# A change to a kernel

A Trainium2 kernel in raw Bass. Each change is traced through the code before it is run; then its result is given, and at the end why.

## The inputs

From the reference program:

~~~python
kernel_name = 'mk_flamingo_gated_d4_seqx_r4_7b1bfe'
~~~

The reference program's inputs, by name, type and shape:

~~~text
x: float32 [4, 512, 256]
ctx_1024: float32 [4, 512, 256]
mask_BxS2_if1: int32 [4, 512]
mask_BxS2_bk0: bool [4, 512]
g_xattn: float32 [4]
g_ffn: float32 [4]
L0_xattn_Wq: float32 [256, 256]
L0_xattn_bq: float32 [256]
L0_xattn_Wk: float32 [256, 256]
L0_xattn_bk: float32 [256]
L0_xattn_Wv: float32 [256, 256]
L0_xattn_bv: float32 [256]
L0_xattn_Wo: float32 [256, 256]
L0_xattn_bo: float32 [256]
L0_ffn_gate_w: float32 [64, 256]
L0_ffn_w_gate: float32 [64, 192, 256]
L0_ffn_w_up: float32 [64, 192, 256]
L0_ffn_w_down: float32 [64, 256, 192]
L1_xattn_igate_w: float32 [4, 768]
L1_xattn_igate_b: float32 [4]
L1_xattn_fgate_w: float32 [4, 768]
L1_xattn_fgate_b: float32 [4]
L1_xattn_out_w: float32 [256]
L1_ffn_w_router: float32 [256]
L1_ffn_W1: float32 [256, 1024]
L1_ffn_b1: float32 [1024]
L1_ffn_W2: float32 [1024, 256]
L1_ffn_b2: float32 [256]
L2_xattn_ln_g: float32 [256]
L2_xattn_ln_b: float32 [256]
L2_xattn_cln_g: float32 [256]
L2_xattn_cln_b: float32 [256]
L2_xattn_Wq: float32 [256, 1024]
L2_xattn_Wkv: float32 [256, 128]
L2_xattn_Wo: float32 [1024, 256]
L2_xattn_Wff1: float32 [256, 2048]
L2_xattn_Wff2: float32 [1024, 256]
L2_ffn_Wp1: float32 [256, 128]
L2_ffn_bp1: float32 [128]
L2_ffn_Wp2: float32 [128, 8]
L2_ffn_bp2: float32 [8]
L2_ffn_W1: float32 [8, 256, 512]
L2_ffn_b1: float32 [8, 512]
L2_ffn_W2: float32 [8, 512, 256]
L2_ffn_b2: float32 [8, 256]
L2_ffn_Wo: float32 [256, 256]
L2_ffn_bo: float32 [256]
L3_xattn_g1: float32 [256]
L3_xattn_b1: float32 [256]
L3_xattn_g2: float32 [256]
L3_xattn_b2: float32 [256]
L3_xattn_Wq: float32 [256, 1024]
L3_xattn_Wkv: float32 [256, 2048]
L3_xattn_Wout: float32 [1024, 256]
L3_ffn_weight: float32 [256, 256]
L3_ffn_bias: float32 [256]
~~~

## The kernel

This version passes the check below. Parts that the changes do not touch are left out, as marked.

~~~python
from contextlib import ExitStack, contextmanager
import concourse.bass as bass
import numpy as np
from concourse import mybir
F32 = mybir.dt.float32
BF16 = mybir.dt.bfloat16
I32 = mybir.dt.int32
U32 = mybir.dt.uint32
ALU = mybir.AluOpType
ACT = mybir.ActivationFunctionType
AX = mybir.AxisListType
P = 128
B, S, D = 4, 512, 256
NT = S // P
DC = D // P
# ... lines 16 to 25 left out
H1, DH1 = 4, 64
# ... lines 27 to 52 left out
        last = nc.vector.bn_stats(s6[:, t, :], src[:, t, :])
# ... lines 54 to 58 left out
        last = nc.vector.bn_aggr(mv[:, t, :], s6[:, t, :])
# ... lines 60 to 83 left out
        last = nc.vector.tensor_scalar(dst[:, t, :], src[:, t, :], mv[:, t, 0:1], rstd[:, t:t + 1],
                                       subtract, mult)
# ... lines 86 to 89 left out
    for last in layernorm_steps(*args, **kwargs):
# ... lines 91 to 99 left out
        last = nc.vector.tensor_scalar(src[:, t, :], src[:, t, :], amax[:, t:t + 1], ROUND, mult, add)
# ... lines 101 to 134 left out
        before, need, count = {}, [0], 0
# ... lines 136 to 144 left out
        before, need, _ = plan(background)
# ... lines 146 to 195 left out
        before, _, _ = plan(background)
# ... lines 197 to 275 left out
        for last in gen:
# ... lines 277 to 279 left out
def run_jobs(jobs, ready, kept):
    def tensor(pe):
        for n, job in enumerate(j for j in jobs if j[0] is not None):
# ... lines 283 to 301 left out
def program(nc, a, out):
    ctx = ExitStack()
    with ctx:
# ... lines 305 to 341 left out
        ctxT = keep("ctxT", [P, DC, S])
# ... lines 343 to 389 left out
def layer0(nc, a, allocate, every, zeroed, G):
    ps, ident, upper, ones, keyrow = G["ps"], G["ident"], G["upper"], G["ones"], G["keyrow"]
    gates, bo0, slot8, weight8 = G["gates"], G["bo0"], G["slot8"], G["weight8"]
    xb, xn, xnT, ctxT, stats, tmp = G["xb"], G["xn"], G["xnT"], G["ctxT"], G["stats"], G["tmp"]
# ... lines 394 to 396 left out
    with ExitStack() as ctx:
# ... lines 398 to 428 left out
        before = keep("before", [P, NT + 1, E])
# ... lines 430 to 484 left out
        def load(sp, b):
            sp.dma_start(ctxT[:, :, :], a["ctxT"][b]).then_inc(ctxT_in, 16)
# ... lines 487 to 494 left out
        def attend_tensor(pe, background={}):
            def prep(i, dst, pairs):
                if i >= 4:
                    pe.wait_ge(prep_kept, i - 3)
                for n, (l, r) in enumerate(pairs):
# ... lines 500 to 502 left out
            for i in range(DC):
                prep(i, ps[:, 2 + i % 4, :], [(wk[:, c, i * P:(i + 1) * P], ctxT[:, c, :]) for c in range(DC)])
            for t in range(NT):
                i = DC + t
                prep(i, ps[:, 2 + i % 4, :], [(ctxT[:, c, t * P:(t + 1) * P], wv[:, c, :]) for c in range(DC)])
# ... lines 508 to 710 left out
def experts(nc, a, sem, G):
# ... lines 712 to 716 left out
    with ExitStack() as ctx:
# ... lines 718 to 746 left out
        with nc.Block() as block:
# ... lines 748 to 793 left out
            def _(pe):
# ... lines 795 to 813 left out
                def down(r, i, first=False):
# ... lines 815 to 818 left out
                    elif not first:
# ... lines 820 to 825 left out
                def step(r, first=False, second=False, final=False):
                    for i in range(RING):
                        if i < RING - 1:
                            turn(r, i + 1)
                        elif not final:
# ... lines 831 to 834 left out
                        elif not first:
# ... lines 836 to 838 left out
                        elif not first:
# ... lines 840 to 858 left out
            def _(act):
                def keep_turned(r, i):
                    act.wait_ge(turned[i], r + 1)
                    nc.scalar.activation(xgT[i][:, :, :], ps[:, i % 2, 0:D].rearrange("p (c s) -> p c s", c=DC),
                                         ACT.Copy).then_inc(xgT_ready[i], 1)
                def keep_hidden(r, i):
                    act.wait_ge(h_turned[i], r + 1)
                    nc.scalar.activation(hT[i][:, :, :], ps[0:IH, 6 + i % 2, 0:2 * P].rearrange("p (j s) -> p j s", j=2),
                                         ACT.Copy).then_inc(hT_ready[i], 1)
                def step(r, first=False, final=False):
                    for i in range(RING):
                        if i < RING - 1:
                            keep_turned(r, i + 1)
                        elif not final:
                            keep_turned(r + 1, 0)
                        act.wait_ge(gu_ready[i], r + 1)
                        nc.scalar.activation(h[i][:, :], ps[:, 2 + i % 2, 0:INTER], ACT.Silu).then_inc(silu_ready[i], 1)
                        if i >= 1:
                            keep_hidden(r, i - 1)
                        elif not first:
                            keep_hidden(r - 1, RING - 1)
                keep_turned(0, 0)
                step(0, first=True)
                with act.Fori(1, N - 1) as r:
                    step(r)
                step(N - 1, final=True)
                keep_hidden(N - 1, RING - 1)
            @block.vector
            def _(v):
                def hidden(r, i):
                    v.wait_ge(silu_ready[i], r + 1)
                    nc.vector.tensor_tensor(h[i][:, :], h[i][:, :], ps[:, 2 + i % 2, INTER:2 * INTER], mult).then_inc(h_ready[i], 1)
                def rows(r, i, first=False):
                    v.wait_ge(y_ready[i], r + 1)
                    if not first:
                        v.wait_ge(y_out[i], 16 * r)
                    nc.vector.tensor_copy(y[i][:, :], ps[:, 4 + i % 2, 0:D]).then_inc(y_kept[i], 1)
                def step(r, first=False, second=False):
                    for i in range(RING):
                        hidden(r, i)
                        if i >= 2:
                            rows(r, i - 2, first)
                        elif not first:
                            rows(r - 1, i + RING - 2, second)
                link = Chain(v, w3_order)
                v.wait_ge(shared_in, 16 * (1 + len(shared1)))
                for last in quantise(nc, link, w3[:, :, :], 2, w3_s[:, 0:2], w3_s[:, 2:4]):
                    pass
                link(last)
                for o in range(2):
                    last = nc.vector.tensor_scalar(w3_d[:, o, :], ident, w3_s[:, 2 + o:3 + o], None, mult)
                last.then_inc(w3_ready, 1)
                v.wait_ge(w3_turned, 1)
                nc.vector.tensor_copy(wq3[:, :, :], ps[:, 6, :].rearrange("p (c o) -> p c o", c=DC)).then_inc(w3_kept, 1)
                nc.vector.tensor_copy(scale3[:, :], ps[:, 7, 0:D]).then_inc(w3_kept, 1)
                step(0, first=True)
                step(1, second=True)
                with v.Fori(2, N) as r:
                    step(r)
                for i in (RING - 2, RING - 1):
                    rows(N - 1, i)
def layer1_weights(nc, scope):
    def keep(name, shape):
        return scope.enter_context(nc.sbuf_tensor(name, shape, F32))
    return [(keep("gw1", [P, 6, 36]), "L1_gw"),
            (keep("gb1", [36, 1]), "L1_gb"),
            (keep("minus1", [H1, H1, P]), "minus1"),
            (keep("wr1", [P, DC, P]), "L1_wr"),
            (keep("w11", [P, DC, F1]), "L1_w1"),
            (keep("b11", [P, FC1]), "L1_b1"),
            (keep("w21", [P, FC1, D]), "L1_w2"),
            (keep("earlier", [P, 7 * P]), "earlier")]
def side_by_side(*parts):
    places = [next(p) for p in parts]
    while any(p is not None for p in places):
        n = min((p, n) for n, p in enumerate(places) if p is not None)[1]
        places[n] = next(parts[n], None)
def layer1(nc, a, allocate, every, zeroed, G):
    ps, ident, gates, slot8, weight8 = (G[k] for k in ("ps", "ident", "gates", "slot8", "weight8"))
    x_d, y_d, outw1, b21 = (G[k] for k in ("x_d", "y_d", "outw1", "b21"))
# ... lines 939 to 944 stand in the diff
            return allocate(name, ctx)
        def keep(name, shape, dt=F32):
            return ctx.enter_context(nc.sbuf_tensor(name, shape, dt))
        def both(name, shape, dt=F32):
            return [keep(f"{name}_{u}", shape, dt) for u in range(PAIR)]
        def sems(name):
            return [sem(f"{name}_{u}") for u in range(PAIR)]
        gw1, gb1, minus1, wr1, w11, b11, w21, earlier = (t for t, _ in G["shared1"])
        xbs = [G["xb"], keep("xb_1", [P, NT, D])]
        xns = [G["xn"], keep("xn_1", [P, NT, D])]
        xnTs = [G["xnT"], keep("xnT_1", [P, DC, S])]
        ctxTs = [G["ctxT"], keep("ctxT_1", [P, DC, S])]
        tmps = [G["tmp"], keep("tmp_1", [P, 2, D])]
        statss = [G["stats"], tuple(keep(f"{n}_1", shape) for n, shape in (
            ("s6", [P, 16, 6]), ("mv", [P, 16, 2]), ("rstd", [P, 16]), ("var", [P, 16]), ("half", [P, 16])))]
        ctxbs = both("ctxb1", [P, NT, D])
        idx8s, w8s = both("idx8", [P, NT * TOPK], U32), both("w8b", [P, NT, TOPK])
        qHs = both("qH1", [P, H1, S])
        works = both("work1", [P, 8 * S])
        yg = both("yg1", [P, TOPK, D])
        yaccs = both("yacc1", [P, NT, D])
        eTs = both("eT1", [P, 4, S])
        vaugs = both("vaug1", [P, NT, H1, 66])
        rowss = both("rows1", [36, 4 * S + 4])
        stacks = both("stack1", [36, S])
        gTs, ens = both("gT1", [P, NT, 36]), both("en1", [P, NT, H1])
        hbs = both("hb1", [P, NT, H1, DH1])
        hns = [e[:, 0:2, :].rearrange("p a (b h d) -> p (a b) h d", b=2, h=H1) for e in eTs]
        smalls = both("small1", [P, 32])
        TILES = PAIR * NT
        y_in = [allocate(f"y_in_{i}") for i in range(2)]
        since = len(every)
        idx_ready, summed, sum_order = sem("B_idx_ready"), sem("B_summed"), sem("B_sum_order")
        names = ("x_in", "ctx_in", "order", "xn_ready", "turned", "xnT_ready",
                 "gates_ready", "gsb_ready", "f_ready", "abs_ready", "softplus", "stack_ready", "stackT_ready", "gT_ready",
                 "en_ready", "gb_ready", "d_ready", "dmask_ready", "qk_ready", "c_ready", "h_ready", "n_ready", "h_kept",
                 "score_ready", "col_ready", "sig_ready", "hid_ready", "hid_kept", "out_ready", "out_kept", "x_ready", "x_out")
        Ls = [{n: sem(f"B{u}_{n}") for n in names} for u in range(PAIR)]
        def take_indices(first_batch):
            for u in range(PAIR):
                nc.gpsimd.tensor_copy(idx8s[u][:, :], slot8[:, bass.ds((first_batch + u) * NT, NT), :].rearrange("p t k -> p (t k)"))\
                    .then_inc(idx_ready, 1)
            nc.gpsimd.wait_ge(idx_ready, PAIR)
        def gather(j, ks=range(TOPK)):
            t, u = divmod(j, PAIR)
            if j >= 2 and ks[0] == 0:
                nc.gpsimd.wait_ge(summed, j - 1)
            for k in ks:
                nc.gpsimd.indirect_dma_start(yg[j % 2][:, k, :], None, y_d[:, :],
                                             bass.IndirectOffsetOnAxis(idx8s[u][:, t * TOPK + k:t * TOPK + k + 1], 0),
                                             bounds_check=SLOTS - 1, oob_is_err=False).then_inc(y_in[j % 2], 16)
        def take_weights(link, first_batch):
            for u in range(PAIR):
                last = nc.vector.tensor_copy(w8s[u][:, :, :], weight8[:, bass.ds((first_batch + u) * NT, NT), :])
            link(last)
        def add_up(link, j, passes):
            t, u = divmod(j, PAIR)
            o = yaccs[u][:, t, :]
            nc.vector.wait_ge(y_in[j % 2], passes * (TILES // 2 * TOPK * 16) + (j // 2 + 1) * TOPK * 16)
            link(nc.vector.tensor_scalar(o, yg[j % 2][:, 0, :], w8s[u][:, t, 0:1], None, mult))
            for k in range(1, TOPK):
                last = nc.vector.scalar_tensor_tensor(out=o, in0=yg[j % 2][:, k, :], scalar=w8s[u][:, t, k:k + 1], in1=o,
                                                      op0=mult, op1=add)
                if k < TOPK - 1:
                    link(last)
            last.then_inc(summed, 1)
        with zeroed(since), nc.Block() as block:
            @block.gpsimd
            def _(pool):
                take_indices(0)
                for j in range(TILES):
                    gather(j)
            @block.vector
            def _(v):
                link = Chain(v, sum_order)
                for u in range(PAIR):
                    for h in range(H1):
                        o = 64 * (1 - h % 2)
                        nc.vector.memset(qHs[u][o:o + 64, h, :], 0.0)
                    nc.vector.memset(stacks[u][:, :], 0.0)
                    nc.vector.memset(vaugs[u][:, :, :, 64:65], 1.0)
                take_weights(link, 0)
                for j in range(TILES):
                    add_up(link, j, 0)
        with nc.Fori(0, B // PAIR) as pair, zeroed(since), nc.Block() as block:
            @block.sync
            def _(sp):
                for u in range(PAIR):
                    b, L = pair * PAIR + u, Ls[u]
                    sp.dma_start(xbs[u][:, :, :], x_d[b]).then_inc(L["x_in"], 16)
                    sp.dma_start(ctxbs[u][:, :, :], a["ctx"][b]).then_inc(L["ctx_in"], 16)
                    sp.dma_start(ctxTs[u][:, :, :], a["ctxT"][b]).then_inc(L["ctx_in"], 16)
                for u in range(PAIR):
                    sp.wait_ge(Ls[u]["x_ready"], 1)
                    sp.dma_start(x_d[pair * PAIR + u], xbs[u][:, :, :]).then_inc(Ls[u]["x_out"], 16)
                for u in range(PAIR):
                    sp.wait_ge(Ls[u]["x_out"], 16)
            @block.gpsimd
            def _(pool):
                def part(u):
                    for n in range(H1 * NT):
                        yield u * (LAG + 0.05) + MLSTM + n + 0.3
                        pool.wait_ge(Ls[u]["d_ready"], n + 1)
                        d = eTs[u][:, n % 4, n % NT * P:(n % NT + 1) * P]
                        nc.gpsimd.affine_select(out=d, in_=d, pattern=[[1, P]], compare_op=ALU.is_ge, fill=0.0, base=0,
                                                channel_multiplier=-1).then_inc(Ls[u]["dmask_ready"], 1)
                def next_rows():
                    yield 0
                    take_indices(pair * PAIR + PAIR)
# ... lines 1054 to 1060 stand in the diff
            @block.tensor
            def _(pe):
                def part(u):
                    late, after = u * LAG, u * LAG_MIX
                    L, xn, xnT, ctxT, qH, eT, vaug = Ls[u], xns[u], xnTs[u], ctxTs[u], qHs[u], eTs[u], vaugs[u]
                    bank = [ps[:, 4 * u + i, :] for i in range(4)]
                    cT = works[u][:, :].rearrange("p (i c s) -> p i c s", i=2, c=NT)
                    wide = works[u][:, :].rearrange("p (f s) -> p f s", f=FC1)
                    G_r = rowss[u][0:H1, 3 * S + 2:4 * S + 2]
                    def turn(k):
                        pe.wait_ge(L["xn_ready"], k + 1)
                        for c in range(DC):
# ... lines 1073 to 1087 stand in the diff
                    for t in range(NT):
                        last = nc.tensor.transpose(bank[3][:, t * 36:(t + 1) * 36], stacks[u][:, t * P:(t + 1) * P], ident[0:36, 0:36])
                    last.then_inc(L["stackT_ready"], 1)
                    yield late + u * 0.05 + MLSTM
                    pe.wait_ge(L["gT_ready"], 1)
                    def product(h):
                        pe.wait_ge(L["c_ready"], NT * (h + 1))
                        if h:
                            pe.wait_ge(L["h_kept"], h)
                        for st in range(NT):
                            for tc in range(st + 1):
                                last = nc.tensor.matmul(bank[2][:, st * 65:(st + 1) * 65], cT[:, h % 2, tc, st * P:(st + 1) * P],
                                                        vaug[:, tc, h, 0:65], start=tc == 0, stop=tc == st)
                        last.then_inc(L["h_ready"], 1)
                    for h in range(H1):
                        yield late + u * 0.05 + MLSTM + NT * h
                        if h:
                            pe.wait_ge(L["d_ready"], NT * h)
                        nc.tensor.matmul(bank[3], minus1[:, h, :], G_r, start=True, stop=True).then_inc(L["gb_ready"], 1)
                        for tc in range(NT):
                            n = h * NT + tc
                            yield late + u * 0.05 + MLSTM + n + 0.1
                            if n >= 2:
                                pe.wait_ge(L["c_ready"], n - 1)
                            nc.tensor.matmul(bank[n % 2][:, tc * P:S], ctxT[:, h // 2, tc * P:(tc + 1) * P], qH[:, h, tc * P:S],
                                             start=True, stop=True).then_inc(L["qk_ready"], 1)
                            if h and tc == PRODUCT:
                                yield late + u * 0.05 + MLSTM + n + 0.15
                                product(h - 1)
                    yield late + u * 0.05 + MLSTM + H1 * NT + 0.2
                    product(H1 - 1)
                    yield after + MIX
                    turn(1)
                    yield after + MIX + 0.4
                    pe.wait_ge(L["h_kept"], H1)
                    pe.wait_ge(L["xnT_ready"], 6)
                    for c in range(DC):
                        last = nc.tensor.matmul(bank[2], wr1[:, c, :], xnT[:, c, :], start=c == 0, stop=c == DC - 1)
                    last.then_inc(L["score_ready"], 1)
                    for f in range(FC1):
                        yield after + MIX + 1 + f / 2
                        if f >= 2:
                            pe.wait_ge(L["hid_kept"], f - 1)
                        for c in range(DC):
                            last = nc.tensor.matmul(bank[f % 2], w11[:, c, f * P:(f + 1) * P], xnT[:, c, :],
                                                    start=c == 0, stop=c == DC - 1)
                        last.then_inc(L["hid_ready"], 1)
                    yield after + MIX + 5
                    pe.wait_ge(L["hid_kept"], FC1)
                    pe.wait_ge(L["col_ready"], 1)
                    for t in range(NT):
                        if t >= 2:
                            yield after + MIX + 5 + t
                            pe.wait_ge(L["out_kept"], t - 1)
                        for f in range(FC1):
                            last = nc.tensor.matmul(bank[2 + t % 2][:, 0:D], wide[:, f, t * P:(t + 1) * P], w21[:, f, :],
                                                    start=f == 0, stop=f == FC1 - 1)
                        last.then_inc(L["out_ready"], 1)
                side_by_side(part(0), part(1))
            @block.scalar
            def _(act):
                def part(u):
                    late, after = u * LAG, u * LAG_MIX
                    L, xnT, qH, eT, hb = Ls[u], xnTs[u], qHs[u], eTs[u], hbs[u]
                    bank = [ps[:, 4 * u + i, :] for i in range(4)]
                    wide = works[u][:, :].rearrange("p (f s) -> p f s", f=FC1)
                    gsb, f_r, a_r = rowss[u][0:36, 0:S], rowss[u][0:H1, S:2 * S], rowss[u][0:H1, 2 * S:3 * S]
                    gT = gTs[u]
                    yield late + TURN + 0.2
                    for c in range(DC):
                        act.wait_ge(L["turned"], c + 1)
                        for s in range(2):
                            r = slice(64 * s, 64 * s + 64)
                            nc.scalar.activation(qH[r, 2 * c + s, :], bank[c][r, :], ACT.Copy).then_inc(L["xnT_ready"], 1)
                    yield late + GATES + 0.4
                    act.wait_ge(L["gsb_ready"], 1)
                    nc.scalar.activation(f_r, gsb[32:36, :], ACT.Copy).then_inc(L["f_ready"], 1)
                    yield late + GATES + 0.8
                    act.wait_ge(L["abs_ready"], 1)
                    nc.scalar.activation(a_r, a_r, ACT.Exp, scale=-1.0).then_inc(L["softplus"], 1)
                    yield late + GATES + 1
                    act.wait_ge(L["softplus"], 1)
                    nc.scalar.activation(a_r, a_r, ACT.Ln, bias=1.0).then_inc(L["softplus"], 1)
                    yield late + GATES + 2
                    act.wait_ge(L["gT_ready"], 1)
                    nc.scalar.activation(ens[u][:, :, :], gT[:, :, 32:36], ACT.Exp, scale=-1.0).then_inc(L["en_ready"], 1)
                    def keep_head(h):
                        act.wait_ge(L["n_ready"], h + 1)
                        n4 = smalls[u][:, 4 * (h % 2):4 * (h % 2) + 4]
                        for t in range(NT):
                            last = nc.scalar.activation(hb[:, t, h, :], bank[2][:, t * 65:t * 65 + 64], ACT.Copy, scale=n4[:, t:t + 1])
                        last.then_inc(L["h_kept"], 1)
                    for n in range(H1 * NT):
                        h, tc = divmod(n, NT)
                        yield late + u * 0.05 + MLSTM + n + 0.2
# ... lines 1183 to 1185 left out
                        nc.scalar.activation(eT[:, n % 4, tc * P:S], bank[3][:, tc * P:S], ACT.Exp, bias=gT[:, tc, h:h + 1])\
                            .then_inc(L["d_ready"], 1)
                        if h and tc == KEEP_HEAD:
                            yield late + u * 0.05 + MLSTM + n + 0.7
                            keep_head(h - 1)
                    yield late + u * 0.05 + MLSTM + H1 * NT + 0.6
                    keep_head(H1 - 1)
                    yield after + MIX + 0.2
                    for c in range(DC):
                        act.wait_ge(L["turned"], DC + c + 1)
                        nc.scalar.activation(xnT[:, c, :], bank[c], ACT.Copy).then_inc(L["xnT_ready"], 1)
# ... lines 1197 to 1199 left out
                    for f in range(FC1):
                        yield after + MIX + 1.2 + f / 2
                        act.wait_ge(L["hid_ready"], f + 1)
                        nc.scalar.activation(wide[:, f, :], bank[f % 2], ACT.Gelu_apprx_tanh, bias=b11[:, f:f + 1])\
# ... lines 1204 to 1206 left out
            def _(v):
                def part(u):
                    late, after = u * LAG, u * LAG_MIX
                    L, xb, xn, tmp, stats = Ls[u], xbs[u], xns[u], tmps[u], statss[u]
                    qH, eT, vaug, hb, hn, en, gT, small = qHs[u], eTs[u], vaugs[u], hbs[u], hns[u], ens[u], gTs[u], smalls[u]
                    bank = [ps[:, 4 * u + i, :] for i in range(4)]
                    cT = works[u][:, :].rearrange("p (i c s) -> p i c s", i=2, c=NT)
                    rows, stack = rowss[u], stacks[u]
                    gsb, f_r, a_r = rows[0:36, 0:S], rows[0:H1, S:2 * S], rows[0:H1, 2 * S:3 * S]
                    G_r = rows[0:H1, 3 * S + 2:4 * S + 2]
                    cs_r = eT[0:H1, 0:2, :].rearrange("p a b -> p (a b)")[:, 0:S + 1]
# ... lines 1218 to 1226 left out
                    for n, last in enumerate(layernorm_steps(nc, link, xb, xn, stats)):
                        yield late + 0.1 + n / 4 + u * 0
                    last.then_inc(L["xn_ready"], 1)
                    v.wait_ge(L["ctx_in"], 32)
                    nc.vector.tensor_copy(vaug[:, :, :, 0:64], ctxbs[u][:, :, :].rearrange("p c (h d) -> p c h d", h=H1))
                    yield late + GATES + 0.2
                    v.wait_ge(L["gates_ready"], 1)
                    nc.vector.tensor_scalar(gsb, bank[2][0:36, :], gb1[:, 0:1], None, add).then_inc(L["gsb_ready"], 1)
                    yield late + GATES + 0.6
                    v.wait_ge(L["f_ready"], 1)
                    nc.vector.scalar_tensor_tensor(out=a_r, in0=f_r, scalar=-1.0, in1=f_r, op0=mult, op1=ALU.max).then_inc(L["abs_ready"], 1)
                    yield late + GATES + 1.4
# ... lines 1239 to 1242 left out
                    link(nc.vector.tensor_tensor(stack[0:H1, :], gsb[0:H1, :], cs_r[:, 0:S], subtract))
                    link(nc.vector.tensor_tensor_scan(G_r, stack[0:H1, :], stack[0:H1, :], -FMAX, ALU.max, ALU.max))
                    nc.vector.tensor_tensor(stack[32:36, :], cs_r[:, 1:S + 1], G_r, add).then_inc(L["stack_ready"], 1)
                    yield late + GATES + 1.8
                    v.wait_ge(L["stackT_ready"], 1)
                    nc.vector.tensor_copy(gT[:, :, :], bank[3][:, 0:NT * 36].rearrange("p (t k) -> p t k", t=NT)).then_inc(L["gT_ready"], 1)
                    def normaliser(h):
                        o = bank[2][:, 0:NT * 65].rearrange("p (t d) -> p t d", t=NT)
                        n4 = small[:, 4 * (h % 2):4 * (h % 2) + 4]
                        v.wait_ge(L["h_ready"], h + 1)
                        v.wait_ge(L["en_ready"], 1)
                        link(nc.vector.tensor_tensor(n4, o[:, :, 64], en[:, :, h], ALU.max))
                        link(nc.vector.scalar_tensor_tensor(out=n4, in0=o[:, :, 64], scalar=-1.0, in1=n4, op0=mult, op1=ALU.max))
                        link(nc.vector.tensor_scalar(n4, n4, 1e-8, None, add))
                        nc.vector.reciprocal(n4, n4).then_inc(L["n_ready"], 1)
                    for n in range(H1 * NT):
                        h, tc = divmod(n, NT)
                        yield late + u * 0.05 + MLSTM + n + 0.5
                        v.wait_ge(L["qk_ready"], n + 1)
                        v.wait_ge(L["dmask_ready"], n + 1)
                        if h >= 2:
                            v.wait_ge(L["h_ready"], h - 1)
                        nc.vector.scalar_tensor_tensor(out=cT[:, h % 2, tc, tc * P:S], in0=bank[n % 2][:, tc * P:S], scalar=DH1 ** -0.5,
                                                       in1=eT[:, n % 4, tc * P:S], op0=mult, op1=mult).then_inc(L["c_ready"], 1)
                        if tc == KEEP_HEAD and h:
                            yield late + u * 0.05 + MLSTM + n + 0.6
                            normaliser(h - 1)
                    yield late + u * 0.05 + MLSTM + H1 * NT + 0.4
                    normaliser(H1 - 1)
                    yield after + NORM
                    v.wait_ge(L["h_kept"], H1)
                    groups = [h.rearrange("p t h d -> p (t h) d") for h in (hb, hn)]
                    for n, last in enumerate(layernorm_steps(nc, link, *groups, stats, NT * H1)):
                        yield after + NORM + n / 4
                    link(last)
                    link(nc.vector.tensor_scalar(tmp[:, 1, :], outw1, 1.0, gates[:, 1:2], add, mult))
                    hrow = hn.rearrange("p t h d -> p t (h d)")
                    for t in range(NT):
                        last = nc.vector.tensor_tensor(hrow[:, t, :], hrow[:, t, :], tmp[:, 1, :], mult)
                    link(last)
                    link(nc.vector.tensor_tensor(xb[:, :, :], xb[:, :, :], hrow, add))
                    for n, last in enumerate(layernorm_steps(nc, link, xb, xn, stats)):
                        yield after + (NORM + MIX) / 2 + 0.25 * n
                    last.then_inc(L["xn_ready"], 1)
                    srow, one_row, sjunk = eT[:, 0, :], eT[:, 1, :], eT[:, 2, :]
                    col, c1, c2, sig = small[:, 8:12], small[:, 12:16], small[:, 16:20], small[:, 20:24]
                    yield after + MIX + 0.6
                    link(nc.vector.memset(one_row, 1.0))
                    v.wait_ge(L["score_ready"], 1)
                    link(nc.vector.tensor_copy(srow, bank[2]))
                    for t in range(NT):
                        last = nc.vector.tensor_tensor_reduce(out=sjunk[:, t * P:(t + 1) * P], in0=srow[:, t * P:(t + 1) * P], in1=ident, scale=1.0,
                                                              scalar=0.0, op0=mult, op1=add, accum_out=col[:, t:t + 1])
                    last.then_inc(L["col_ready"], 1)
                    v.wait_ge(L["col_ready"], 1)
                    for t in range(NT):
                        yield after + MIX + 1 + t
                        link(nc.vector.scalar_tensor_tensor(out=sjunk, in0=srow, scalar=col[:, t:t + 1], in1=one_row,
                                                            op0=ALU.is_gt, op1=mult, accum_out=c1[:, t:t + 1]))
                        last = nc.vector.scalar_tensor_tensor(out=sjunk, in0=srow, scalar=col[:, t:t + 1],
                                                              in1=earlier[:, 3 * P - t * P:3 * P - t * P + S], op0=ALU.is_equal,
                                                              op1=mult, accum_out=c2[:, t:t + 1])
                        link(last)
                    yield after + MIX + 5
                    link(nc.vector.tensor_tensor(c1, c1, c2, add))
                    v.wait_ge(L["sig_ready"], 1)
                    link(nc.vector.tensor_scalar(sig, sig, 1.0, None, add))
                    link(nc.vector.reciprocal(sig, sig))
                    link(nc.vector.scalar_tensor_tensor(out=sig, in0=c1, scalar=float(KEEP), in1=sig, op0=ALU.is_lt, op1=mult))
                    for t in range(NT):
                        yield after + MIX + 5.5 + t
                        v.wait_ge(L["out_ready"], t + 1)
                        o = tmp[:, t % 2, :]
                        nc.vector.tensor_tensor(o, bank[2 + t % 2][:, 0:D], b21, add).then_inc(L["out_kept"], 1)
                        v.wait_ge(L["out_kept"], t + 1)
                        link(nc.vector.scalar_tensor_tensor(out=o, in0=o, scalar=sig[:, t:t + 1], in1=xn[:, t, :], op0=mult, op1=add))
                        last = nc.vector.scalar_tensor_tensor(out=xb[:, t, :], in0=o, scalar=gates[:, 5:6], in1=xb[:, t, :],
                                                              op0=mult, op1=add)
                    last.then_inc(L["x_ready"], 1)
                def next_sums():
                    link = Chain(v, sum_order)
# ... lines 1324 to 1335 stand in the diff
    ps, ident, gates = (G[k] for k in ("ps", "ident", "gates"))
    xb, xn, xnT, ctxT, stats, tmp = (G[k] for k in ("xb", "xn", "xnT", "ctxT", "stats", "tmp"))
    least, sums, recip, x_d = (G[k] for k in ("least", "sums", "recip", "x_d"))
    bo2, bias3, wq3, scale3 = (G[k] for k in ("bo2", "bias3", "wq3", "scale3"))
    with ExitStack() as ctx:
        def keep(name, shape, dt=F32):
            return ctx.enter_context(nc.sbuf_tensor(name, shape, dt))
        ln2 = keep("ln2", [P, 4, DC])
        ln3 = keep("ln3", [P, 4, DC])
        wp1 = keep("wp1", [P, DC, NAV])
        bp1 = keep("bp1", [P, 1])
        wp2 = keep("wp2", [P, E2])
        bp2 = keep("bp2", [1, E2])
        wo2f = keep("wo2f", [P, DC, D])
        arena = keep("arena", [P, 40 * 256])
        wq2 = keep("wq2", [P, DC, INNER])
        wk2 = keep("wk2", [P, DC, P])
        wv2 = keep("wv2", [P, DC, DH2])
        xb2 = keep("xb2", [P, NT, D])
        xnT2 = keep("xnT2", [P, DC, S])
        cnT = keep("cnT", [P, DC, S])
        ctxb = keep("ctxb", [P, NT, D])
        qT = [keep(f"qT_{i}", [P, S]) for i in range(2)]
        kH = [[keep(f"kH_{i}{s}", [P, KEYS3]) for s in range(2)] for i in range(2)]
        vh = [keep(f"vh_{i}", [P, KEYS3 // P, P]) for i in range(2)]
        work = keep("work", [P, 2 * 8 * S])
        wide = keep("wide", [P, 8, S])
        pbuf = keep("pbuf", [P, 4, KEYS3])
        small = keep("small", [P, 64])
        we1 = work[:, 0:DC * FE2].rearrange("p (c f) -> p c f", c=DC)
        we2 = work[:, DC * FE2:DC * FE2 + FEC * D].rearrange("p (c f) -> p c f", c=FEC)
        be1 = keep("be1", [P, FEC])
        be2 = keep("be2", [P, DC])
        def cut(start, *shape):
            n = int(np.prod(shape))
            names = "bcd"[:len(shape)]
            v = arena[:, start:start + n]
            return v.rearrange(f"p (b c) -> p b c", b=shape[0]), start + n
        wo2, at = cut(0, HP, D)
        wff1, at = cut(at, DC, 2 * FF2)
        wff2, at = cut(at, FFC, D)
        assert at <= 40 * 256
        wqx, at = cut(0, DC, INNER)
        wkx, at = cut(at, DC, INNER)
        wvx, at = cut(at, DC, INNER)
        wox, at = cut(at, HP, D)
        keysT, at = cut(at, DC, KEYS3)
        assert at <= 40 * 256
        mask_u8 = keep("mask_u8", [P, S], mybir.dt.uint8)
        mask3 = keep("mask3", [P, KEYS3])
        xqT = keep("xqT", [P, DC, S], BF16)
        pick = keep("pick", [1, 8], U32)
        since = len(every)
        x_in, ctx_in, mask_in, arena_in, arena3_in, out_done = (
            sem(n + "_C") for n in ("x_in", "ctx_in", "mask_in", "arena_in", "arena3_in", "out_done"))
        order = sem("dve_orderC")
        const_in = sem("constC_in")
        loads = [(ln2[:, :, :], "L2_ln"), (wk2[:, :, :], "L2_wk"), (wv2[:, :, :], "L2_wv"), (wq2[:, :, :], "L2_wq"),
                 (ln3[:, :, :], "L3_ln"), (wp1[:, :, :], "L2_wp1"), (bp1[:, :], "L2_bp1"),
                 (wp2[:, :], "L2_wp2"), (bp2[:, :], "L2_bp2"), (wo2f[:, :, :], "L2_wof")]
        link = Chain(nc.vector, order)
        def pe_turn(src, turned):
            for c in range(DC):
                for t in range(NT):
                    last = nc.tensor.transpose(ps[:, c, t * P:(t + 1) * P], src[:, t, c * P:(c + 1) * P], ident)
                last.then_inc(turned, 1)
        N2 = {n: sem("N2_" + n) for n in ("xn_ready", "cn_ready", "ready", "kept")}
        def q_job(w, xT, g):
            def product(pe):
                for c in range(DC):
                    last = nc.tensor.matmul(ps[:, 7, :], w[:, c, g * P:(g + 1) * P], xT[:, c, :], start=c == 0, stop=c == DC - 1)
                return last
            return product, lambda v: nc.vector.tensor_scalar(qT[g % 2][:, :], ps[:, 7, :], -DH2 ** -0.5, None, mult)
        def k_job():
            def product(pe):
                for c in range(DC):
                    last = nc.tensor.matmul(ps[:, 7, :], wk2[:, c, :], cnT[:, c, :], start=c == 0, stop=c == DC - 1)
                return last
            def copy(v):
                for s in range(2):
# ... lines 1416 to 1428 left out
        def norm_jobs():
            def begin(v):
                v.wait_ge(x_in, 16)
                v.wait_ge(ctx_in, 16)
            def keep_x(c):
                return lambda v: nc.vector.tensor_scalar(xnT2[:, c, :], ps[:, 7, :], ln2[:, 0, c:c + 1], ln2[:, 1, c:c + 1], mult, add)
            def keep_ctx(c):
                def run(v):
                    nc.vector.tensor_copy(ctxT[:, c, :], ps[:, 7, :])
# ... lines 1438 to 1503 left out
        def l2_vector(v, background={}):
# ... lines 1505 to 1510 left out
            for n, t in enumerate(LAST_FIRST):
# ... lines 1512 to 1571 left out
        def q_product(g, bank):
            for c in range(DC):
                last = nc.tensor.matmul(ps[:, bank, :], wqx[:, c, g * P:(g + 1) * P], latT[:, c, :], start=c == 0, stop=c == DC - 1)
            return last
        def key_product(g, kb, bank):
            for c in range(DC):
                last = nc.tensor.matmul(ps[:, bank, :], wkx[:, c, g * P:(g + 1) * P], keysT[:, c, kb * BANK:(kb + 1) * BANK],
                                        start=c == 0, stop=c == DC - 1)
            return last
        def value_product(g, kb, bank):
            for i in range(4):
                tok = slice((4 * kb + i) * P, (4 * kb + i + 1) * P)
                for c in range(DC):
                    last = nc.tensor.matmul(ps[:, bank, i * P:(i + 1) * P], keysT[:, c, tok], wvx[:, c, g * P:(g + 1) * P],
                                            start=c == 0, stop=c == DC - 1)
            return last
        def by_token(bank):
            return ps[:, bank, :].rearrange("p (i d) -> p i d", i=4)
# ... lines 1590 to 1601 left out
        firsts = [(2, lambda bank: key_product(0, 0, bank), "keys", 0), (3, lambda bank: value_product(0, 0, bank), "values", 0),
                  (4, lambda bank: q_product(0, bank), "queries", 0), (5, lambda bank: key_product(0, 1, bank), "keys", 1),
                  (6, lambda bank: value_product(0, 1, bank), "values", 1)]
        def keep_first(bank, product, kind, kb):
            if kind == "keys":
                for s in range(2):
                    r = slice(64 * s, 64 * s + 64)
                    last = nc.scalar.activation(kH[0][s][r, kb * BANK:(kb + 1) * BANK], ps[r, bank, :], ACT.Copy)
                return last
            if kind == "values":
                return nc.scalar.activation(vh[0][:, 4 * kb:4 * kb + 4, :], by_token(bank), ACT.Copy)
            return nc.scalar.activation(qT[0][:, :], ps[:, bank, :], ACT.Copy, scale=-DH2 ** -0.5)
# ... lines 1614 to 1638 left out
        def l3_scalar(act):
            for c in range(DC):
                nc.scalar.activation(keysT[:, c, 0:S], ctxT[:, c, :], ACT.Identity, bias=ln3[:, 1, c:c + 1],
                                     scale=ln3[:, 0, c:c + 1]).then_inc(M["keys_ready"], 1)
            for n, first in enumerate(firsts):
# ... lines 1644 to 1701 left out
        def load_next(sp, b):
            sp.dma_start(xb2[:, :, :], x_d[b]).then_inc(x_in, 16)
            sp.dma_start(ctxb[:, :, :], a["ctx"][b]).then_inc(ctx_in, 16)
# ... lines 1705 to 1795 left out
def kernel(**inputs):
# ... lines 1797 to 1817 left out
    minus1 = _np.zeros((H1, H1, P), _np.float32)
    for h in range(H1):
        minus1[h, h] = -1
    gw1 = _np.zeros((3 * D, 36), _np.float32)
    gw1[:, 0:H1] = i["L1_xattn_igate_w"].T
    gw1[:, 32:36] = i["L1_xattn_fgate_w"].T
    gb1 = _np.zeros((36, 1), _np.float32)
    gb1[0:H1, 0] = i["L1_xattn_igate_b"]
# ... lines 1826 to 1828 left out
    arrays = {
# ... lines 1830 to 1838 left out
        "ctxT": i["ctx_1024"].transpose(0, 2, 1).reshape(B, DC, P, S).transpose(0, 2, 1, 3),
# ... lines 1840 to 1850 left out
        "L1_gw": rows(gw1),
# ... lines 1852 to 1889 left out
~~~

## The check

Each version is built for the chip and then run in the instruction-level simulator with its race detector on. The run must end, and the outputs must be finite and agree with the reference within bounds. A version can fail by a data race, a semaphore race, a deadlock, NaN or inf, wrong values, a read of memory that it has not written, or a refusal by the build. The simulator fills memory that was never written with NaN and refuses most reads of bytes that still belong to an earlier tile. The race detector takes semaphore waits and drains, with what follows from them, as order. Queue order serves between TensorE's matmuls and transposes, except in the row-tile case below; on another engine it does not order a compute instruction's write after an earlier compute instruction's read, whatever the distance. It also counts as data races, when nothing orders them, two engines on one PSUM bank and 32-partition quadrant, reads included; two matmuls from different row tiles of one tiling mode into one bank and quadrant; and two Pool instructions in which different Q7 cores both read or both write the same 16 partitions, the cores being counted from each operand's start partition. A wait on an engine's compute instruction covers its earlier compute instructions. Most reads of SBUF or PSUM bytes last written under another tensor's name are refused, padding included.

## Change 1, to the kernel above

~~~diff
--- before.py
+++ after.py
@@ -939,6 +939,7 @@
     PAIR = 2
     LAG, LAG_MIX = 0.05, 8
     PRODUCT, KEEP_HEAD = 1, 3
+    SUMS = (4, 4.1, 6.5, 8.2, 16.9, 20.9, 44, 45)
     TURN, GATES, MLSTM, NORM, MIX = 5, 5.4, 8, 25, 33
     with ExitStack() as ctx:
         def sem(name):
@@ -1054,7 +1055,7 @@
                     for j in range(TILES // 2):
                         gather(j)
                     for n in range(H1 * NT):
-                        yield LAG + MLSTM + n + 0.4
+                        yield MLSTM + n + 0.4
                         j, k = divmod(n * 2, TOPK)
                         gather(TILES // 2 + j, range(k, k + 2))
                 side_by_side(part(0), part(1), next_rows())
@@ -1073,15 +1074,16 @@
                             for t in range(NT):
                                 last = nc.tensor.transpose(bank[c][:, t * P:(t + 1) * P], xn[:, t, c * P:(c + 1) * P], ident)
                             last.then_inc(L["turned"], 1)
+                    yield late
+                    pe.wait_ge(L["ctx_in"], 32)
+                    for n, c in enumerate(range(2 * DC)):
+                        nc.tensor.matmul(bank[2][0:36, :], gw1[:, 2 + c, :], ctxT[:, c % DC, :], start=n == 0, stop=False)
                     yield late + TURN
                     turn(0)
                     yield late + GATES
                     pe.wait_ge(L["xnT_ready"], 4)
-                    pe.wait_ge(L["ctx_in"], 32)
-                    g_terms = [(gw1[:, h // 2, :], qH[:, h, :]) for h in range(H1)] + \
-                              [(gw1[:, 2 + c, :], ctxT[:, c % 2, :]) for c in range(4)]
-                    for n, (l, r) in enumerate(g_terms):
-                        last = nc.tensor.matmul(bank[2][0:36, :], l, r, start=n == 0, stop=n == len(g_terms) - 1)
+                    for h in range(H1):
+                        last = nc.tensor.matmul(bank[2][0:36, :], gw1[:, h // 2, :], qH[:, h, :], start=False, stop=h == H1 - 1)
                     last.then_inc(L["gates_ready"], 1)
                     yield late + GATES + 1.6
                     pe.wait_ge(L["stack_ready"], 1)
@@ -1324,12 +1326,7 @@
                     yield 1
                     take_weights(link, pair * PAIR + PAIR)
                     for j in range(TILES):
-                        if j < TILES // 2:
-                            yield 1 + j / 4
-                        elif j < TILES - 2:
-                            yield LAG + MLSTM + NT * (j - TILES // 2 + 1) + 0.9
-                        else:
-                            yield 38 + j
+                        yield SUMS[j]
                         add_up(link, j, pair + 1)
                 side_by_side(part(0), part(1), next_sums())
 def layers2to3(nc, a, sem, every, zeroed, G, out):
~~~

### Trace

1. Hunks in order.
 - Hunk 1 adds the tuple `SUMS`, eight places, one per `add_up` tile.
 - Hunk 2 (Pool, `next_rows`) drops `LAG` from the place of the late gathers. It touches `yg`, `y_in` and the wait on `summed`.
 - Hunk 3 (TensorE) moves the four `ctxT` gate matmuls and the `ctx_in` wait to place `late`. The group in `bank[2][0:36, :]` stays open across `turn(0)`, and the four `qH` terms follow with `start=False`.
 - Hunk 4 (VectorE, `next_sums`) replaces the computed places with `SUMS[j]`. It touches `yaccs`, `yg` and `summed`.

2. Hunk 3, accumulation. Does anything clear or overwrite the open group? The first matmul has `start=n == 0` on `bank[2][0:36, :]`, which is bank 2 for u=0 and bank 6 for u=1. The Trainium skill's PSUM page says `first_mm` clears the bits of that bank on the written quadrants only, here partitions 0-63. `turn(0)` writes `bank[c]` with c = 0, 1, so it lands in banks 0, 1 or 4, 5. The next users of bank 2 are the VectorE read after `gates_ready` and then `product`. The terms are the same eight: `gw1[:, 2 + c, :]` with `ctxT[:, c % DC, :]`, DC = 2, and four `qH` terms, with stop at h = 3. The sum is the same up to rounding order.

3. Hunk 3, ordering. `pe.wait_ge(L["ctx_in"], 32)` needs both 16-count DMAs, so `ctxT` has landed. `qH` is still read after `xnT_ready` reaches 4. Could the earlier write of bank 2 meet the previous trip's `bank[2 + t % 2]` reads? `sp.dma_start(ctxTs[u]...)` begins each trip with no wait although TensorE read `ctxT` in the trip before, so the Block boundary must already separate trips. TensorE now waits for both batches' `ctx_in` before `turn(0)`, and SP issues those loads without waiting for anyone. No cycle comes from here.

4. Gather counts. `n * 2` for 16 values of n gives 32 gathers for the four tiles 4 to 7, so TOPK is 8. Tile 4 takes n = 0..3, tile 5 n = 4..7, tile 6 n = 8..11 and tile 7 n = 12..15. `nc.gpsimd.wait_ge(summed, j - 1)` is issued at n = 0 (summed >= 3), n = 4 (>= 4), n = 8 (>= 5) and n = 12 (>= 6). `summed` is created after `since`, so `zeroed(since)` applies to it; only `y_in` lies before it and needs `passes`.

5. First trips. At place 0 Pool issues `take_indices` and gathers 0 to 3. Gather 3 waits for summed >= 2. VectorE runs `add_up` 0 and 1 at 4 and 4.1, and neither waits on Pool beyond gathers 0 and 1. These move on. `add_up(2)` at 6.5 lets gather 4 through, and `add_up(3)` at 8.2 lets gather 5 through at Pool place 12.4.

6. Middle trip, n = 8. Pool's gather 6 sits at `MLSTM + n + 0.4` = 16.4 and waits for summed >= 5, which needs `add_up(4)`. VectorE places that at 16.9 (before the change: 0.05 + 8 + 4 + 0.9 = 12.95). VectorE's own items below 16.9 include the n = 8 steps at 16.5 (u=0) and 0.05 + 0.05 + 8 + 8 + 0.5 = 16.6 (u=1). Each first does `v.wait_ge(L["dmask_ready"], n + 1)`, so 9. The question is whether both `affine_select` n = 8 stand ahead of gather 6 on Pool.

7. For u=0 the place is 16.3, ahead. For u=1 it is `u * (LAG + 0.05) + MLSTM + n + 0.3`, nominally 16.4 too: a tie on paper. `side_by_side` takes the smallest `(p, n)`, so an exact tie would put part(1) first. The doubles have to be worked out.

8. Doubles for n = 8.
 - 0.1 + 8: 0.1 is 56294995342131.2 units of 2^-49, and rounds to ...131 units above 8.
 - Adding 8 moves to units of 2^-48: 28147497671065.5, halfway, to even: 28147497671066 above 16.
 - Adding 0.3 (84442493013196.8 units) gives 112589990684262.8, rounded to ...263.
 - The gather: 16 + 0.4, with 0.4 = 112589990684262.4 units, rounds to ...262.
 The gather's place is smaller by one unit, so gather 6 is issued before the u=1 `affine_select` of n = 8.

9. Consequence. Pool stops at `wait_ge(summed, 5)`. `summed` stands at 4 after `add_up` 0 to 3. VectorE reaches u=1, n = 8 (16.6) and waits for `dmask_ready` >= 9 of `Ls[1]`, whose ninth increment comes from the `affine_select` queued behind the Pool wait. `add_up(4)` at 16.9 is queued behind that VectorE wait. Neither engine can move, whatever the timing. Before the change the gather's place was 16.45, after the u=1 select, and `add_up(4)` came at 12.95, so neither half of this cycle existed.

10. Remaining trips. At n = 0 the two places are 8 + ...525 and 8 + ...525 in units of 2^-49, an exact tie, so part(1) goes first; summed >= 3 is met anyway. At n = 12 the rounding repeats that of n = 8 (same binade), and `add_up(5)` at 20.9 lies behind the u=1 step at 20.6, so the same cycle would form there. Tiles 6 and 7 at 44 and 45 keep their old places.

11. Weighing. The moved gate matmuls hold. The new places close a cycle between Pool and VectorE on the first pass through the pair loop: Pool's gather 6 waits for `summed`, and VectorE waits for `dmask_ready` of u=1. It depends only on the emitted order, not on run-time timing. No earlier race was found in the printed lines. The forecast is a deadlock.

Verdict before the run: it deadlocks (chance of passing: 4 in 100).

### Result

The version deadlocked.

~~~text
DeadlockException: Deadlock detected!
simulate(): machine quiescent with 45 timeline(s) still parked — deadlock:
  core 0 I-4838: parked on SemWait { wait: SyncWait { sync_type: semaphore, id: 235, ant_name: Some("B0_x_ready"), wait_mode: sem_ge_imm, wait_value: Some(1), wait_reg: None }, receive_overhead_ns: 0 }
  core 0 I-5054: parked on SemWait { wait: SyncWait { sync_type: semaphore, id: 203, ant_name: Some("B_summed"), wait_mode: sem_ge_imm, wait_value: Some(5), wait_reg: None }, receive_overhead_ns: 8 }
  core 0 I-5279: parked on SemWait { wait: SyncWait { sync_type: semaphore, id: 137, ant_name: Some("B1_c_ready"), wait_mode: sem_ge_imm, wait_value: Some(9), wait_reg: None }, receive_overhead_ns: 29 }
  core 0 I-5599: parked on SemWait { wait: SyncWait { sync_type: semaphore, id: 226, ant_name: Some("B0_n_ready"), wait_mode: sem_ge_imm, wait_value: Some(2), wait_reg: None }, receive_overhead_ns: 8 }
[cut]
~~~

## Trying a fix

Steps 6 to 9 found this: `B_summed` parked at 5 is Pool's gather 6, and `B1_c_ready` at 9 wants the blocked u=1, n = 8 product. Step 10's n = 12 twin shares the gather place. One place behind both selects mends both and keeps every `SUMS` entry.

~~~diff
--- before.py
+++ after.py
@@ -1056,5 +1056,5 @@
                         gather(j)
                     for n in range(H1 * NT):
-                        yield MLSTM + n + 0.4
+                        yield MLSTM + n + 0.42
                         j, k = divmod(n * 2, TOPK)
                         gather(TILES // 2 + j, range(k, k + 2))
~~~

The gathers now follow both selects of their n by 0.02 or more, far above rounding. VectorE can pass 16.6 and 20.6 and reach `add_up(4)` and `add_up(5)`, whose data come from gathers already issued. No count or buffer changes. The remaining risk is a fault hidden behind the deadlock, in the early gate matmuls or the late sums; the trace's checks of banks, `ctx_in` and `summed` make that unlikely. Chance of passing: 90 in 100.

The patched version passed the check.

The pass confirms that the cycle is gone and that nothing it hid fails; the patched version was not run on a chip. The patch cures the fault, at n = 12 too. It gives up hunk 2 in effect: no Pool item lies between 0.42 and the old 0.45, so Pool's order is the earlier kernel's. Hunks 3 and 4 stay, though neither was run alone.

## Why change 1 failed

The rule: a wait must not be issued ahead of work on its own queue that leads, directly or through the in-order queues of other engines, to the increment it needs. Here the `yield` places fix both orders. In the passing kernel gather 6 stood at 16.45, behind the u=1 select, and `add_up(4)` at 12.95, ahead of that batch's n = 8 step. Either was enough.

A chip would hang too: the Trainium skill's hang guide lists unsatisfiable semaphore waits as a cause.

The trace in hindsight. The trace reached the real cause. Steps 6 to 9 decided it, step 8 above all: recounted, its roundings hold. The exact tie at n=0 in step 10 also holds.

Step 3 inferred that "the Block boundary must already separate trips". That does not follow from the unguarded load: at the end of each trip SP waits for `x_ready` of both batches, which follows VectorE's last reads of the banks and the TensorE work before them, so the next loads of `ctxT` are already ordered after the old reads. The printed lines do not show what the boundary does. The deadlocked run does not test the point; the patched version keeps the same moved matmuls and passed.

The result settles that Pool stopped at the wait step 9 forecast. The second cycle named in step 10, at n=12, was never reached. The patched version lacks it: gather 7 now begins at 20.42, behind the u=1 select at 20.4, while `add_up(5)` stays at 20.9.

To carry over. When sort keys set the issue order of several engines, check for each moved wait that its increment does not depend on work now queued behind it. Where two keys look equal, work out the doubles, since one rounding step can decide which comes first.
